# A change to a kernel

A Trainium2 kernel in raw Bass. Each change is traced through the code before it is run; then its result is given, and at the end why.

## The inputs

The reference program's inputs, by name, type and shape:

~~~text
x: float32 [3125, 128]
src: int32 [100000]
dst: int32 [100000]
edge_attr_16: float32 [100000, 16]
edge_attr_6: float32 [100000, 6]
L0_gnn_W: float32 [128, 128]
L0_gnn_a: float32 [4, 80]
L1_gnn_W_neigh: float32 [128, 128]
L1_gnn_b_neigh: float32 [128]
L1_gnn_W_self: float32 [128, 128]
L1_gnn_b_self: float32 [128]
L2_gnn_Wg: float32 [128, 128]
L2_gnn_Ws: float32 [128, 128]
L2_gnn_bg: float32 [128]
L2_gnn_W1: float32 [128, 512]
L2_gnn_b1: float32 [512]
L2_gnn_W2: float32 [512, 512]
L2_gnn_b2: float32 [512]
L2_gnn_W3: float32 [512, 128]
L2_gnn_b3: float32 [128]
L3_gnn_W: float32 [128, 128]
L3_gnn_b: float32 [128]
L3_gnn_We: float32 [6, 128]
L3_gnn_be: float32 [128]
~~~

## The kernel

This version passes the check below. Parts that the changes do not touch are left out, as marked.

~~~python
import concourse.bass as bass
from concourse import mybir
from contextlib import ExitStack
FP32 = mybir.dt.float32
BF16 = mybir.dt.bfloat16
FP16 = mybir.dt.float16
I32 = mybir.dt.int32
ALU = mybir.AluOpType
ACT = mybir.ActivationFunctionType
AX = mybir.AxisListType.X
ds = bass.ds
N = 3125
E = 100000
F = 128
HEADS, HF = 4, 32
EF0, EF3 = 16, 6
HID = 512
KH = HID // F
TS = 96
NT = -(-N // TS)
LAST = N - TS * (NT - 1)
NPAD = NT * TS
EP, EC = 125, 800
CH = 128
GR = 4
UN = 4
NBIN = 2 * NT
NC = -(-(E // CH + NBIN) // (GR * UN)) * GR * UN
NG = NC // GR
SLOTS = GR * UN
BANK = 512
DW = 3136
DB = [(b * BANK, min(BANK, DW - b * BANK)) for b in range(-(-DW // BANK))]
HB = 3
LOW = HB * BANK
HW_ = DW - LOW
BLOCKS = [64, 96, 160, 240, 240]
W = 16
R_DST, R_DC, R_SL, R_EA, R_E6 = 0, 1, 2, 3, 7
TW = F + HEADS
E6C = 3 * EF3
OCOL = TS + E6C
HCOL = 64
FAR = 20000.0
XS = 4096.0
ALPHA = 0.2
EPS = 1e-5
RNE = 12582912.0
AR = 4
BT = 4
NB = -(-NT // BT)
class Steps:
    def __init__(self, eng, sem):
        self.eng, self.sem, self.n, self.at = eng, sem, 0, 0
    def done(self, ins):
        ins.then_inc(self.sem, 1)
        self.n += 1
    def wait(self):
        self.eng.wait_ge(self.sem, self.at + self.n)
    def __call__(self, ins):
        self.done(ins)
        self.wait()
def gnn_stack(nc, x, src, dst, ea16, ea6, W0, a0, Wn, bn, Wsf, bs, Wg, Ws, bg, W1, b1, W2, b2, W3, b3, W4, b4, We, be, out):
    ctx = ExitStack()
    with ctx:
        def sb(name, shape, dt=FP32):
            return ctx.enter_context(nc.sbuf_tensor(name, shape, dt))
        def sem(name):
            return ctx.enter_context(nc.semaphore(name))
        def dram(name, shape, dt=FP32):
            return nc.dram_tensor(name, shape, dt, kind="Internal").ap()
# ... lines 72 to 76 left out
        arenaC = sb("arenaC", [128, 6 * EC + 500])
# ... lines 78 to 106 left out
        carry = sb("carry", [EP, NBIN])
        binsi = sb("binsi", [128, NBIN], I32)
        tmap = sb("tmap", [1, NG], I32)
        st = sb("st", [128, 3, NT])
        places = sb("places", [EP, 2, SLOTS], I32)
        rowid = sb("rowid", [128, 2, SLOTS], I32)
        smalls = sb("smalls", [128, 2, 48])
        ea16s = arenaA[0:EP, 0:EC * EF0]
        rec = arenaB[0:EP, :].rearrange("p (c w) -> p c w", w=W)
        recb = arenaB[0:EP, :].bitcast(BF16).rearrange("p (c w) -> p c w", w=2 * W)
        parts = [arenaC[0:EP, k * EC:(k + 1) * EC] for k in range(6)]
        srci, dsti = parts[0].bitcast(I32), parts[1].bitcast(I32)
        srcf, half, tidf, work, pos = parts[0], parts[1], parts[2], parts[3], parts[4]
        posi = parts[5].bitcast(I32)
        MB = max(BLOCKS)
# ... lines 122 to 129 left out
        HE = EC // 2 * EF3
        ysflat = ys[:, :, :].rearrange("p t f -> p (t f)")
        e6h = [ysflat[0:EP, 0:HE], esum[0:EP, 0:HE]]
        TP = 3
        TT = NT // TP
        tpiece = ysflat[0:TS, HE:HE + TT * TW].rearrange("p (t w) -> p t w", w=TW)
        SC = (NPAD - HE) // W
        PADS = -(-NC // SC)
# ... lines 138 to 144 left out
        recs = arenaA[:, :].rearrange("p (c w) -> p c w", w=W)
# ... lines 146 to 149 left out
        msg = arenaB[:, o:o + SLOTS * F].rearrange("p (s f) -> p s f", f=F); o += SLOTS * F
        gt = arenaB[:, o:o + SLOTS * TW].rearrange("p (s w) -> p s w", w=TW); o += SLOTS * TW
        assert o <= EC * W
        zerow = arenaC[:, 6 * EC - BANK:6 * EC]
        lut = arenaD[0:TS, 2 * NPAD - NC * 6:2 * NPAD].bitcast(BF16).rearrange("p (c h) -> p c h", h=12)
        o = 0
        stat = arenaC[:, o:o + UN * GR * 64].bitcast(BF16).rearrange("p (s f) -> p s f", f=128); o += UN * GR * 64
        statf = arenaC[:, o:o + UN * GR * TS].rearrange("p (s f) -> p s f", f=TS); o += UN * GR * TS
        dT = arenaC[0:TS, o:o + UN * GR * 64].bitcast(BF16).rearrange("p (s f) -> p s f", f=128); o += UN * GR * 64
        assert o <= 6 * EC
        ring = arenaB[0:TS, 0:AR * DW // 2].bitcast(FP16).rearrange("p (s d) -> p s d", s=AR)
        o = (AR + 1) * DW // 2
        ring0 = arenaB[0:TS, AR * DW // 2:o].bitcast(FP16)
        w1s = arenaB[:, o:o + HID]; o += HID
        w2s = arenaB[:, o:o + KH * HID].rearrange("p (k n) -> p k n", k=KH); o += KH * HID
        w3s = arenaB[:, o:o + KH * F].rearrange("p (k n) -> p k n", k=KH); o += KH * F
# ... lines 166 to 172 left out
        BW = BT * TS
        h0 = arenaC[:, 0:BW]
        h1 = arenaC[:, BW:BW * (1 + KH)].rearrange("p (k n) -> p k n", k=KH)
        h2 = arenaC[:, BW * (1 + KH):BW * (1 + 2 * KH)].rearrange("p (k n) -> p k n", k=KH)
        xr, yr = xs[0:TS, :, :], ys[0:TS, :, :]
        acc = [ctx.enter_context(nc.psum_tensor(f"acc{b}", [128, BANK], FP32)) for b in range(8)]
        psT = acc[7][0:TS, 0:256].bitcast(BF16).rearrange("p (j e) -> p j e", j=GR)
        psS = acc[7][:, 256:256 + GR * HEADS * 3]
        ld_ends, ld_x, ld_e16, ld_e6, ld_w, ld_w2, ld_w3 = (
            sem(n) for n in ("ld_ends", "ld_x", "ld_e16", "ld_e6", "ld_w", "ld_w2", "ld_w3"))
        pool_step, pool_passed, consts, sent_done, e6_split = (sem(n) for n in ("pool_step", "pool_passed", "consts", "sent_done", "e6_split"))
        prep_in, prep_out = sem("prep_in"), sem("prep_out")
        piece_ready, piece_done = sem("piece_ready"), sem("piece_done")
        ein_ready, eT_in, eT_out, el_in, el_out = (sem(n) for n in ("ein_ready", "eT_in", "eT_out", "el_in", "el_out"))
# ... lines 187 to 190 left out
        gathered = [sem(f"gathered{s}") for s in range(SLOTS)]
        stat_ready, statf_ready, turned, dT_ready = (sem(n) for n in ("stat_ready", "statf_ready", "turned", "dT_ready"))
        src_logits, looked, shifted, exped, msg_ready = (sem(n) for n in ("src_logits", "looked", "shifted", "exped", "msg_ready"))
        hot_ready, main_done, copied, six_out, six_zero, released = (
            sem(n) for n in ("hot_ready", "main_done", "copied", "six_out", "six_zero", "released"))
# ... lines 196 to 199 left out
        count_in = [sem(f"count_in{s}") for s in range(AR + 1)]
        elu_in, elu_exp, root_in, root_out, x_ready = (sem(n) for n in ("elu_in", "elu_exp", "root_in", "root_out", "x_ready"))
        xh_ready, halves_ready, xT_in, xT_ready = (sem(n) for n in ("xh_ready", "halves_ready", "xT_in", "xT_ready"))
        tile_used, neigh_out, deg_in, deg_out = (sem(n) for n in ("tile_used", "neigh_out", "deg_in", "deg_out"))
        blk_ready, blk_used, out_done = sem("blk_ready"), sem("blk_used"), sem("out_done")
        mlp_in, mlp_out = sem("mlp_in"), sem("mlp_out")
        TURNS = NG // UN
        def load_codes(eng, i, k):
            word = eng.value_load(tmap[0:1, ds(i * UN + k, 1)], min_val=1 << GR, max_val=((NBIN + 2) << GR) - 1)
            return word // (1 << GR), word % (1 << GR)
        def bit(ends, j):
            return ends // (1 << j) % 2
        def code_of(code, ends, j):
            for before in range(j):
                code = code + bit(ends, before)
            return code
        block = ctx.enter_context(nc.Block())
        @block.sync
        def _(sp):
# ... lines 219 to 225 left out
            for h in range(HEADS):
                for k in range(2):
                    sp.dma_start(ablk[HF * h:HF * h + HF, HEADS * (1 - k) + h:HEADS * (1 - k) + h + 1],
                                 a0[h:h + 1, HF * k:HF * k + HF].rearrange("a d -> d a"), allow_slow_non_contiguous=True).then_inc(ld_w, 16)
            for j in range(8):
                sp.dma_start(edgeblk[EF0 * j:EF0 * j + EF0, HEADS * j:HEADS * j + HEADS],
                             a0[:, 2 * HF:2 * HF + EF0].rearrange("h d -> d h"), allow_slow_non_contiguous=True).then_inc(ld_w, 16)
            for lo, hi in ((0, 112), (112, EP)):
                sp.dma_start(ea16s[lo:hi, :], ea16.rearrange("(p c) d -> p (c d)", p=EP)[lo:hi, :]).then_inc(ld_e16, 16)
# ... lines 235 to 241 left out
            for to, frm in ((wnT[:, :], Wn), (wsT[:, :], Wsf),
# ... lines 243 to 252 left out
                            (wext[OCOL + 1:OCOL + 2, :], be.rearrange("(a f) -> a f", a=1))):
                sp.dma_start(to, frm, allow_slow_non_contiguous=True).then_inc(ld_w2, 16)
            for k in range(TP):
                sp.wait_ge(piece_ready, k + 1)
                sp.dma_start(table[k * TT * TS:(k + 1) * TT * TS, :].rearrange("(t p) f -> p t f", p=TS),
                             tpiece).then_inc(piece_done, 16)
            for h in range(2):
                sp.wait_ge(scattered[h], 8 * EC)
            sp.dma_start(arenaA[:, :], records.rearrange("(p c) w -> p (c w)", c=NC)).then_inc(recs_in, 16)
            for h in range(2):
                sp.sem_inc(half_free[h], 1)
            with sp.Fori(0, NT) as t:
                for h, (lo, hi) in enumerate(((0, LOW), (LOW, DW))):
                    sp.wait_ge(half_out[h], t + 1)
                    sp.dma_start(counts[ds(t, 1), :, lo:hi].rearrange("t p d -> p (t d)"), stage[:, lo:hi]).then_inc(half_stored[h], 16)
                    sp.wait_ge(half_stored[h], t * 16 + 16)
                    sp.sem_inc(half_free[h], 1)
# ... lines 270 to 289 left out
        def _(pool):
# ... lines 291 to 315 left out
            pool.sem_inc(consts, 1)
            pool.wait_ge(ld_e6, 64)
            for k in range(2):
                e = e6h[k].rearrange("p (c d) -> p c d", d=EF3)
                to = recb[:, k * (EC // 2):(k + 1) * (EC // 2), :]
                for part in range(3):
                    at = 2 * R_E6 + EF3 * part
                    step(nc.gpsimd.tensor_copy(to[:, :, at:at + EF3], e))
                    if part < 2:
                        step(nc.gpsimd.tensor_tensor(e, e, to[:, :, at:at + EF3], ALU.subtract))
            pool.wait_ge(sent_done, 16 * PADS)
            HALF = SLOTS
            def scatter(i):
                for h in range(2):
                    c0 = i * (2 * HALF) + h * HALF
                    if not (isinstance(i, int) and i == 0):
                        pool.wait_ge(scattered[h], i * (16 * HALF))
                    step.done(nc.gpsimd.tensor_copy(places[:, h, :], posi[:, ds(c0, HALF)]))
                    step(nc.gpsimd.tensor_copy(batch[:, h, :, :], rec[:, ds(c0, HALF), :]))
                    pool.sem_inc(pool_passed, 1)
                    for s in range(HALF):
                        nc.gpsimd.indirect_dma_start(
                            out=records, out_offset=bass.IndirectOffsetOnAxis(ap=places[:, h, s:s + 1], axis=0),
                            in_=batch[:, h, s, :], in_offset=None).then_inc(scattered[h], 16)
            start = 0
            before = step.n
            for blk, cols in enumerate(BLOCKS):
                pool.wait_ge(ranked, blk + 1)
                pool.wait_ge(el_out, (start + cols) // 32)
                if start + cols == EC:
                    nc.gpsimd.iota(mf[:, 1, :], pattern=[[1, NC + 1]], base=0, channel_multiplier=0,
# ... lines 347 to 357 left out
            step.n = before + 2 * (EC // HALF)
            pool.wait_ge(recs_in, 16)
            pool.wait_ge(piece_done, 16 * TP)
            def row_ids(i, half):
                step(nc.gpsimd.tensor_copy(
                    rowid[:, half, :],
                    recs[:, ds(i * SLOTS, SLOTS), R_DST:R_DST + 1].rearrange("p c w -> p (c w)").bitcast(I32)))
                pool.sem_inc(pool_passed, 1)
            def gather(k, half):
                for s in range(k * GR, (k + 1) * GR):
                    nc.gpsimd.indirect_dma_start(
                        out=gt[:, s, :], out_offset=None, in_=table,
                        in_offset=bass.IndirectOffsetOnAxis(ap=rowid[:, half, s:s + 1], axis=0)).then_inc(gathered[s], 16)
            def gathers(i, half):
                row_ids(i, half)
                for k in range(UN):
                    pool.wait_ge(msg_ready, i * UN + (k + 1 - UN))
                    pool.sem_inc(pool_passed, 1)
                    gather(k, half)
            row_ids(0, 0)
            for k in range(UN):
                gather(k, 0)
            with pool.Fori(0, (TURNS - 1) // 2) as i:
                step.at = i * 2
                gathers(i * 2 + 1, 1)
                gathers(i * 2 + 2, 0)
            assert TURNS % 2 == 1
        @block.tensor
        def _(pe):
            pe.wait_ge(consts, 2)
            pe.wait_ge(ld_w, 16 * (1 + 2 * HEADS + 8))
            nc.tensor.transpose(acc[0][:, 0:F], w0s[:, :], ident[:, :]).then_inc(prep_in, 1)
            pe.wait_ge(prep_out, 1)
            nc.tensor.matmul(acc[1][:, 0:2 * HEADS], w0T[:, :], ablk[:, :], start=True, stop=True).then_inc(prep_in, 1)
            pe.wait_ge(ld_w2, 16 * 16)
            nc.tensor.transpose(acc[2][:, 0:F], wnT[:, :], ident[:, :]).then_inc(prep_in, 1)
# ... lines 394 to 396 left out
            def turn_x(q, first):
                if q == 8:
                    pe.wait_ge(xT_ready, first + 1)
                for t in range(q * BT, min(NT, q * BT + BT)):
                    last = nc.tensor.transpose(acc[q % 8][:, (t % BT) * TS:(t % BT + 1) * TS], xs[0:TS, t, :], ident[0:TS, 0:TS])
                last.then_inc(xT_in, 1)
# ... lines 403 to 411 left out
            nc.tensor.matmul(acc[4][0:EP, 0:NBIN], tril[0:EP, 0:EP], bins[0:EP, 0, :], start=True, stop=True)
            nc.tensor.matmul(acc[4][:, 128:128 + NBIN], ones[0:EP, :], bins[0:EP, 0, :], start=True, stop=True).then_inc(prefix_in, 1)
            def edge_logits(i):
                pe.wait_ge(ein_ready, i + 1)
                for k in range(4):
                    last = nc.tensor.transpose(acc[5][:, k * EP:(k + 1) * EP], ein[:, k * 128:(k + 1) * 128], ident[0:EP, 0:EP])
                last.then_inc(eT_in, 1)
                pe.wait_ge(eT_out, i + 1)
                for k in range(4):
                    last = nc.tensor.matmul(acc[6][0:EP, k * 32:(k + 1) * 32], eT[:, k * EP:(k + 1) * EP], edgeblk[:, :],
                                            start=True, stop=True)
                last.then_inc(el_in, 1)
# ... lines 424 to 436 left out
            pe.wait_ge(lut_act, 25)
            pe.wait_ge(el_out, EC // 32)
            pe.wait_ge(prep_out, 4 + NT)
            pe.wait_ge(offs_read, 1)
            pe.wait_ge(zero_ready, 1)
            for b in range(7):
                last = nc.tensor.matmul(acc[b][:, :], zerob[:, :], zerow[:, :].bitcast(BF16)[:, 0:BANK], start=True, stop=False, skip_group_check=True)
            def turn_stat(i, k):
                pe.wait_ge(stat_ready, i * UN + k + 1)
                if not (isinstance(i, int) and i * UN + k == 0):
                    pe.wait_ge(looked, i * UN + k)
                for j in range(GR):
                    last = nc.tensor.transpose(psT[:, j, :], stat[:, (k % UN) * GR + j, 0:TS], identb[:, :])
                last.then_inc(turned, 1)
            def look_up(i, k):
                pe.wait_ge(dT_ready, i * UN + k + 1)
                for j in range(GR):
                    c = (i * UN + k) * GR + j
                    last = nc.tensor.matmul(psS[:, j * 12:(j + 1) * 12], dT[:, (k % UN) * GR + j, :],
                                            lut[:, ds(c, 1), :].rearrange("p c h -> p (c h)"), start=True, stop=True)
                last.then_inc(src_logits, 1)
            def products(i, k, j, high):
                s = (k % UN) * GR + j
                pe.wait_ge(hot_ready, (i * UN + k) * GR + (j + 1))
                for b, (at, n) in enumerate(DB[HB:] if high else DB[:HB]):
                    nc.tensor.matmul(acc[b + HB * high][:, 0:n], stat[:, s, :], hot[k % 2 * GR + j][:, b * BANK:b * BANK + n],
                                     start=False, stop=False, skip_group_check=True)
                nc.tensor.matmul(acc[6][0:TS, HCOL:HCOL + F], statf[:, s, :], msg[:, s, :],
                                 start=False, stop=False, skip_group_check=True).then_inc(main_done, 1)
            def group(i, k, ahead, chunk):
                for j in range(GR):
                    chunk(j)
                    if ahead and j == 0:
                        turn_stat(i, k + 2)
                    if ahead and j == 1:
                        look_up(i, k + 2)
            def turn(i, last=False):
                for k in range(UN):
                    ahead = not (last and k + 2 >= UN)
                    pe.wait_ge(msg_ready, i * UN + k + 1)
                    pe.wait_ge(statf_ready, i * UN + k + 1)
                    code, ends = load_codes(pe, i, k)
                    with pe.If(ends % (1 << (GR - 1)) != 0):
                        def chunk(j):
                            own = code_of(code, ends, j)
                            pe.wait_ge(released, own)
                            with pe.If(own % 2 == 1):
                                products(i, k, j, 0)
                            with pe.Else():
                                products(i, k, j, 1)
                        group(i, k, ahead, chunk)
                    with pe.Else():
                        pe.wait_ge(released, code)
                        with pe.If(code % 2 == 1):
                            group(i, k, ahead, lambda j: products(i, k, j, 0))
                        with pe.Else():
                            group(i, k, ahead, lambda j: products(i, k, j, 1))
            for k in range(2):
                turn_stat(0, k)
                look_up(0, k)
            turn(0)
            with pe.Fori(1, TURNS - 1) as i:
                turn(i)
            turn(TURNS - 1, last=True)
# ... lines 501 to 515 left out
                def count_tile(k, tile, start):
                    for h, half in enumerate((xh, xl)):
                        for b, (at, n) in enumerate(DB):
                            last = nc.tensor.matmul(acc[b][:, 0:n], half[:, ds(k, 1), :].rearrange("p t f -> p (t f)"),
                                                    tile[:, at:at + n], start=start and h == 0, stop=False,
                                                    skip_group_check=True)
                    last.then_inc(tile_used, 1)
# ... lines 523 to 572 left out
        def _(act):
            act.wait_ge(prep_in, 1)
            nc.scalar.copy(w0T[:, :], acc[0][:, 0:F]).then_inc(prep_out, 1)
            act.wait_ge(prep_in, 2)
            nc.scalar.copy(wcat[:, 0:F], w0s[:, :])
            nc.scalar.copy(wcat[:, F:F + 2 * HEADS], acc[1][:, 0:2 * HEADS]).then_inc(prep_out, 1)
            act.wait_ge(prep_in, 4)
            nc.scalar.copy(wnT[:, :], acc[2][:, 0:F]).then_inc(prep_out, 1)
            nc.scalar.copy(wsT[:, :], acc[3][:, 0:F]).then_inc(prep_out, 1)
            def copy_xT(first):
                for q in range(NB):
                    n = min(NPAD - q * BW, BW)
                    act.wait_ge(xT_in, first + q + 1)
                    nc.scalar.copy(xT[:, q * BW:q * BW + n], acc[q % 8][:, 0:n]).then_inc(xT_ready, 1)
            copy_xT(0)
            for t in range(NT):
# ... lines 589 to 592 left out
                if t % TT == TT - 1:
                    ins.then_inc(piece_ready, 1)
                nc.scalar.copy(ssrc[:, t, :], acc[t % 4][0:TS, TW:TW + HEADS]).then_inc(prep_out, 1)
            act.wait_ge(ld_e16, 32)
            def edge_logits(i):
                nc.scalar.copy(ein[:, :], ea16s[:, ds(i * 512, 512)]).then_inc(ein_ready, 1)
                act.wait_ge(eT_in, i + 1)
                nc.scalar.copy(eT[:, :], acc[5][:, 0:4 * EP]).then_inc(eT_out, 1)
                act.wait_ge(el_in, i + 1)
                nc.scalar.copy(rec[:, ds(i * 32, 32), R_EA:R_EA + HEADS],
                               acc[6][0:EP, 0:128].rearrange("p (c h) -> p c h", h=HEADS)).then_inc(el_out, 1)
            with act.Fori(0, EC // 32) as i:
                edge_logits(i)
            def exp_group(i, k):
                act.wait_ge(shifted, i * UN + k + 1)
                nc.scalar.activation(smalls[:, k % 2, 16:32], smalls[:, k % 2, 0:16], ACT.Exp).then_inc(exped, 1)
            def copy_stat(i, k):
                act.wait_ge(turned, i * UN + k + 1)
                s = (k % UN) * GR
                nc.scalar.copy(dT[:, s:s + GR, :], psT[:, :, :]).then_inc(dT_ready, 1)
                if not (isinstance(i, int) and i * UN + k < UN):
                    act.wait_ge(main_done, (i * UN + k) * GR - (UN - 1) * GR)
                nc.scalar.copy(statf[:, s:s + GR, :], stat[:, s:s + GR, 0:TS]).then_inc(statf_ready, 1)
            def evacuate(code, high):
                banks = list(enumerate(DB))[HB:2 * HB] if high else list(enumerate(DB))[:HB]
                for b, (at, n) in banks:
                    last = nc.scalar.copy(stage[:, at:at + n], acc[b][0:TS, 0:n])
                last.then_inc(copied, 1)
                act.wait_ge(copied, code)
                for b, (at, n) in banks:
                    last = nc.scalar.copy(acc[b][0:TS, 0:n], zerow[0:TS, 0:n])
                last.then_inc(half_out[high], 1)
            def chunk_end(i, k, j, code):
                c = (i * UN + k) * GR + j
                order = nc.s_assert_within((code + 1) // 2, 1, NT,
                                           skip_runtime_bounds_check_because="only real bins have ends, and there are 2 NT")
                act.wait_ge(main_done, c + 1)
                with act.If(code % 2 == 1):
                    act.wait_ge(half_free[0], order)
                    evacuate(code, 0)
                with act.Else():
                    act.wait_ge(half_free[1], order)
                    nc.scalar.copy(stage[:, 2 * LOW:DW], acc[6][0:TS, 0:DW - 2 * LOW])
                    nc.scalar.copy(ys[0:TS, ds(order - 1, 1), :].rearrange("p t f -> p (t f)"), acc[6][0:TS, HCOL:HCOL + F]).then_inc(six_out, 1)
                    act.wait_ge(six_out, order)
                    nc.scalar.copy(acc[6][0:TS, 0:HCOL + F], zerow[0:TS, 0:HCOL + F]).then_inc(six_zero, 1)
                    act.wait_ge(six_zero, order)
                    act.wait_ge(half_out[0], order)
                    act.sem_inc(released, 1)
                    evacuate(code, 1)
                    act.wait_ge(half_out[1], order)
                    act.sem_inc(released, 1)
            def turn(i, last=False):
                for k in range(UN):
                    code, ends = load_codes(act, i, k)
                    if not (last and k + 1 >= UN):
                        exp_group(i, k + 1)
                    if not (last and k + 2 >= UN):
                        copy_stat(i, k + 2)
                    with act.If(ends != 0):
                        for j in range(GR):
                            with act.If(bit(ends, j) == 1):
                                chunk_end(i, k, j, code_of(code, ends, j))
            act.wait_ge(lut_pe, 1)
# ... lines 657 to 661 left out
                last = nc.scalar.copy(lut[:, (k % 2) * (NC // 2):(k % 2 + 1) * (NC // 2), k // 2], acc[k % 4][0:TS, 0:NC // 2])
                last.then_inc(lut_act, 1)
            act.wait_ge(lut_act, 25)
            act.sem_inc(lut_in, 1)
            act.wait_ge(maps_ready, 1)
            act.sem_inc(released, 2)
            copy_stat(0, 0)
            exp_group(0, 0)
            copy_stat(0, 1)
            turn(0)
            with act.Fori(1, TURNS - 1) as i:
                turn(i)
            turn(TURNS - 1, last=True)
            act.wait_ge(main_done, NC)
            for b, (at, n) in enumerate(DB):
                last = nc.scalar.copy(esum[TS:128, at:at + n], acc[b][TS:128, 0:n])
            last.then_inc(esum_ready, 1)
            act.wait_ge(elu_in, 1)
            nc.scalar.activation(scr, scr, ACT.Exp).then_inc(elu_exp, 1)
            for lay in range(4):
                act.wait_ge(root_in, lay + 1)
# ... lines 683 to 706 left out
        def _(dve):
            step = Steps(dve, dve_step)
            V = nc.vector
# ... lines 710 to 722 left out
            dve.wait_ge(consts, 2)
            step.wait()
            for t in range(NT):
                step(V.scalar_tensor_tensor(pos, tidf, binid[0:EP, t:t + 1], half, ALU.is_equal, ALU.mult,
# ... lines 727 to 786 left out
            step(V.tensor_scalar(mf[:, 2, 0:NC], mf[:, 1, 0:NC], endc[:, 0:1], None, ALU.is_ge))
            dve.wait_ge(el_out, EC // 32)
            V.scalar_tensor_tensor(inTile, mf[:, 1, 0:NC], endc[:, 1:2], mf[:, 2, 0:NC], ALU.is_lt, ALU.mult).then_inc(lut_in, 1)
            for b in range(NBIN):
                step(V.scalar_tensor_tensor(mf[0:1, 0, :], mf[0:1, 1, :], bins[0:1, 4, b:b + 1], mf[0:1, 0, :], ALU.is_ge, ALU.add))
# ... lines 792 to 800 left out
            step(V.memset(stat[:, :, :], 0.0))
            V.memset(stat[:, :, OCOL:OCOL + 2], 1.0).then_inc(maps_ready, 1)
            dve.wait_ge(maps_ready, 1)
            dve.wait_ge(consts, 3)
            dve.wait_ge(recs_in, 16)
            V.memset(zerow[:, :], 0.0).then_inc(zero_ready, 1)
            def stat_tiles(i, k):
                s = (k % UN) * GR
                if not (isinstance(i, int) and i * UN + k < UN):
                    dve.wait_ge(main_done, (i * UN + k) * GR - (UN - 1) * GR)
                V.tensor_tensor(stat[:, s:s + GR, 0:TS],
                                iotas[:, :].rearrange("p (a f) -> p a f", a=1).to_broadcast([128, GR, TS]),
                                recs[:, ds((i * UN + k) * GR, GR), R_SL:R_SL + 1].to_broadcast([128, GR, TS]), ALU.is_equal)
            def stat_features(i, k):
                s = (k % UN) * GR
                V.tensor_copy(stat[:, s:s + GR, TS:OCOL],
                              recsb[:, ds((i * UN + k) * GR, GR), 2 * R_E6:2 * R_E6 + E6C]).then_inc(stat_ready, 1)
            def one_hot(i, k, j):
                c = (i * UN + k) * GR + j
                if not (isinstance(i, int) and c < 2 * GR):
                    dve.wait_ge(main_done, c - (2 * GR - 1))
                V.tensor_scalar(hot[k % 2 * GR + j], iotad[:, :], recs[:, ds(c, 1), R_DC:R_DC + 1].rearrange("p c w -> p (c w)"),
                                None, ALU.is_equal).then_inc(hot_ready, 1)
            PER_TURN = 7 * UN
            def attention(i, k, hots=False, stats=False):
                s = (k % UN) * GR
                z, e = smalls[:, k % 2, 0:16], smalls[:, k % 2, 16:32]
                m, n = smalls[:, k % 2, 32:36], smalls[:, k % 2, 36:40]
                z3, e3 = z.rearrange("p (j h) -> p j h", h=HEADS), e.rearrange("p (j h) -> p j h", h=HEADS)
                over = [v.rearrange("p (j a) -> p j a", a=1).to_broadcast([128, GR, HEADS]) for v in (m, n)]
                dve.wait_ge(src_logits, i * UN + k + 1)
                V.tensor_reduce(z, psS[:, :].rearrange("p (a b) -> p a b", b=3), AX, ALU.add).then_inc(looked, 1)
                if hots:
                    one_hot(i, k - 1, 0)
                dve.wait_ge(looked, i * UN + k + 1)
                step.done(V.tensor_tensor(z3, z3, recs[:, ds((i * UN + k) * GR, GR), R_EA:R_EA + HEADS], ALU.add))
                if hots:
                    one_hot(i, k - 1, 1)
                step.wait()
                for j in range(GR):
                    dve.wait_ge(gathered[s + j], (i + k // UN) * 16 + 16)
                step.done(V.tensor_tensor(z3, z3, gt[:, s:s + GR, F:TW], ALU.add))
                if stats:
                    stat_tiles(i, k + 2)
                step.wait()
                step.done(V.scalar_tensor_tensor(z, z, ALPHA, z, ALU.mult, ALU.max))
                if stats:
                    stat_features(i, k + 2)
                step.wait()
                step(V.tensor_reduce(m, z3, AX, ALU.max))
                V.tensor_tensor(z3, z3, over[0], ALU.subtract).then_inc(shifted, 1)
                if hots:
                    one_hot(i, k - 1, 2)
                dve.wait_ge(exped, i * UN + k + 1)
                step.done(V.tensor_reduce(n, e3, AX, ALU.add))
                if hots:
                    one_hot(i, k - 1, 3)
                step.wait()
                step(V.reciprocal(n, n))
                step(V.tensor_tensor(e3, e3, over[1], ALU.mult))
                if not (isinstance(i, int) and i * UN + k < UN):
                    dve.wait_ge(main_done, (i * UN + k) * GR - (UN - 1) * GR)
                to = msg[:, s:s + GR, :].rearrange("p j (h d) -> p j h d", h=HEADS)
                frm = gt[:, s:s + GR, 0:F].rearrange("p j (h d) -> p j h d", h=HEADS)
                at4 = e3.rearrange("p j (h a) -> p j h a", a=1).to_broadcast([128, GR, HEADS, HF])
                V.tensor_tensor(to, frm, at4, ALU.mult).then_inc(msg_ready, 1)
            def turn(i, last=False):
                for k in range(UN):
                    if last and k + 1 >= UN:
                        for j in range(GR):
                            one_hot(i, k, j)
                    else:
                        attention(i, k + 1, hots=True, stats=not (last and k + 3 >= UN))
            for k in range(3):
                stat_tiles(0, k)
                stat_features(0, k)
            attention(0, 0)
            turn(0)
            before = step.n
            with dve.Fori(1, TURNS - 1) as i:
# ... lines 881 to 896 left out
            def wide(v):
                return v.rearrange("p (t a) -> p t a", a=1).to_broadcast([TS, NT, F])
            def norm():
                step(V.tensor_reduce(st[0:TS, 0, :], yr, AX, ALU.add))
                step(V.tensor_scalar(st[0:TS, 0, :], st[0:TS, 0, :], -1.0 / F, None, ALU.mult))
                step(V.tensor_tensor(xr, yr, wide(st[0:TS, 0, :]), ALU.add))
                step(V.tensor_tensor(yr, xr, xr, ALU.mult))
                step(V.tensor_reduce(st[0:TS, 0, :], yr, AX, ALU.add))
                V.tensor_scalar(st[0:TS, 0, :], st[0:TS, 0, :], 1.0 / F, EPS, ALU.mult, ALU.add).then_inc(root_in, 1)
            for lay in range(4):
                norm()
                dve.wait_ge(root_out, lay + 1)
                step(V.reciprocal(st[0:TS, 2, :], st[0:TS, 1, :]))
                V.tensor_tensor(xr, xr, wide(st[0:TS, 2, :]), ALU.mult).then_inc(x_ready, 1)
                if lay == 3:
                    break
                dve.wait_ge(x_ready, lay + 1)
                dve.wait_ge(xh_ready, lay + 1)
                V.scalar_tensor_tensor(xl, xr, XS, xh, ALU.mult, ALU.subtract).then_inc(halves_ready, 1)
                if lay == 0:
                    dve.wait_ge(deg_in, 1)
# ... lines 918 to 922 left out
                if lay == 1:
                    dve.wait_ge(tile_used, NT * 2)
                    for b, (at, n) in enumerate(DB):
                        V.scalar_tensor_tensor(neT[:, at:at + n], acc[b][:, 0:n], 1.0 / XS, rdeg[:, at:at + n],
                                               ALU.mult, ALU.mult).then_inc(neigh_out, 1)
                for q in range(NB):
                    n = min(NT - q * BT, BT)
# ... lines 930 to 932 left out
                    if lay < 2:
                        V.tensor_tensor(yb, ps, xb, ALU.add).then_inc(blk_used, 1)
                    else:
                        V.scalar_tensor_tensor(yb, ps, 0.0, xb, ALU.max, ALU.add).then_inc(blk_used, 1)
                dve.wait_ge(blk_used, NB * (lay + 1))
    return nc
_INS = ['x', 'src', 'dst', 'edge_attr_16', 'edge_attr_6', 'L0_gnn_W', 'L0_gnn_a', 'L1_gnn_W_neigh', 'L1_gnn_b_neigh',
        'L1_gnn_W_self', 'L1_gnn_b_self', 'L2_gnn_Wg', 'L2_gnn_Ws', 'L2_gnn_bg', 'L2_gnn_W1', 'L2_gnn_b1', 'L2_gnn_W2',
        'L2_gnn_b2', 'L2_gnn_W3', 'L2_gnn_b3', 'L3_gnn_W', 'L3_gnn_b', 'L3_gnn_We', 'L3_gnn_be']
def kernel(**inputs):
# ... lines 943 to 948 left out
    for name in _INS:
        a = _np.ascontiguousarray(inputs[name])
        arrays[f"in_{name}"] = a
        args.append(nc.dram_tensor(f"in_{name}", a.shape, _mybir.dt.from_np(a.dtype), kind="ExternalInput").ap())
    args.append(nc.dram_tensor("out", (N, F), FP32, kind="ExternalOutput").ap())
# ... lines 954 to 957 left out
~~~

## The check

Each version is built for the chip and then run in the instruction-level simulator with its race detector on. The run must end, and the outputs must be finite and agree with the reference within bounds. A version can fail by a data race, a semaphore race, a deadlock, NaN or inf, wrong values, a read of memory that it has not written, or a refusal by the build. The simulator fills memory that was never written with NaN and refuses most reads of bytes that still belong to an earlier tile. The race detector takes semaphore waits and drains, with what follows from them, as order. Queue order serves between TensorE's matmuls and transposes, except in the row-tile case below; on another engine it does not order a compute instruction's write after an earlier compute instruction's read, whatever the distance. It also counts as data races, when nothing orders them, two engines on one PSUM bank and 32-partition quadrant, reads included; two matmuls from different row tiles of one tiling mode into one bank and quadrant; and two Pool instructions in which different Q7 cores both read or both write the same 16 partitions, the cores being counted from each operand's start partition. A wait on an engine's compute instruction covers its earlier compute instructions. Most reads of SBUF or PSUM bytes last written under another tensor's name are refused, padding included.

## Change 1, to the kernel above

~~~diff
--- before.py
+++ after.py
@@ -23,11 +23,13 @@
 EP, EC = 125, 800
 CH = 128
 GR = 4
-UN = 4
+UN = 8
+RG = 4
 NBIN = 2 * NT
-NC = -(-(E // CH + NBIN) // (GR * UN)) * GR * UN
+NC = -(-(E // CH + NBIN) // (GR * RG)) * GR * RG
 NG = NC // GR
-SLOTS = GR * UN
+TURNS = -(-NG // UN)
+SLOTS = GR * RG
 BANK = 512
 DW = 3136
 DB = [(b * BANK, min(BANK, DW - b * BANK)) for b in range(-(-DW // BANK))]
@@ -110,7 +112,7 @@
         st = sb("st", [128, 3, NT])
         places = sb("places", [EP, 2, SLOTS], I32)
         rowid = sb("rowid", [128, 2, SLOTS], I32)
-        smalls = sb("smalls", [128, 2, 48])
+        smalls = sb("smalls", [128, 2, 80])
         ea16s = arenaA[0:EP, 0:EC * EF0]
         rec = arenaB[0:EP, :].rearrange("p (c w) -> p c w", w=W)
         recb = arenaB[0:EP, :].bitcast(BF16).rearrange("p (c w) -> p c w", w=2 * W)
@@ -154,9 +156,9 @@
         lut = arenaD[0:TS, 2 * NPAD - NC * 6:2 * NPAD].bitcast(BF16).rearrange("p (c h) -> p c h", h=12)
         o = 0
         stat = arenaC[:, o:o + UN * GR * 64].bitcast(BF16).rearrange("p (s f) -> p s f", f=128); o += UN * GR * 64
-        statf = arenaC[:, o:o + UN * GR * TS].rearrange("p (s f) -> p s f", f=TS); o += UN * GR * TS
-        dT = arenaC[0:TS, o:o + UN * GR * 64].bitcast(BF16).rearrange("p (s f) -> p s f", f=128); o += UN * GR * 64
-        assert o <= 6 * EC
+        statf = arenaC[:, o:o + SLOTS * TS].rearrange("p (s f) -> p s f", f=TS); o += SLOTS * TS
+        dT = arenaC[0:TS, o:o + 2 * GR * 64].bitcast(BF16).rearrange("p (s f) -> p s f", f=128); o += 2 * GR * 64
+        assert o <= 6 * EC - BANK
         ring = arenaB[0:TS, 0:AR * DW // 2].bitcast(FP16).rearrange("p (s d) -> p s d", s=AR)
         o = (AR + 1) * DW // 2
         ring0 = arenaB[0:TS, AR * DW // 2:o].bitcast(FP16)
@@ -177,7 +179,7 @@
         xr, yr = xs[0:TS, :, :], ys[0:TS, :, :]
         acc = [ctx.enter_context(nc.psum_tensor(f"acc{b}", [128, BANK], FP32)) for b in range(8)]
         psT = acc[7][0:TS, 0:256].bitcast(BF16).rearrange("p (j e) -> p j e", j=GR)
-        psS = acc[7][:, 256:256 + GR * HEADS * 3]
+        psS = acc[7][:, 256:256 + 2 * GR * HEADS * 3]
         ld_ends, ld_x, ld_e16, ld_e6, ld_w, ld_w2, ld_w3 = (
             sem(n) for n in ("ld_ends", "ld_x", "ld_e16", "ld_e6", "ld_w", "ld_w2", "ld_w3"))
         pool_step, pool_passed, consts, sent_done, e6_split = (sem(n) for n in ("pool_step", "pool_passed", "consts", "sent_done", "e6_split"))
@@ -203,7 +205,8 @@
         tile_used, neigh_out, deg_in, deg_out = (sem(n) for n in ("tile_used", "neigh_out", "deg_in", "deg_out"))
         blk_ready, blk_used, out_done = sem("blk_ready"), sem("blk_used"), sem("out_done")
         mlp_in, mlp_out = sem("mlp_in"), sem("mlp_out")
-        TURNS = NG // UN
+        def groups(last):
+            return NG - (TURNS - 1) * UN if last else UN
         def load_codes(eng, i, k):
             word = eng.value_load(tmap[0:1, ds(i * UN + k, 1)], min_val=1 << GR, max_val=((NBIN + 2) << GR) - 1)
             return word // (1 << GR), word % (1 << GR)
@@ -370,18 +373,18 @@
                         in_offset=bass.IndirectOffsetOnAxis(ap=rowid[:, half, s:s + 1], axis=0)).then_inc(gathered[s], 16)
             def gathers(i, half):
                 row_ids(i, half)
-                for k in range(UN):
-                    pool.wait_ge(msg_ready, i * UN + (k + 1 - UN))
+                for k in range(RG):
+                    pool.wait_ge(msg_ready, i * RG + (k + 1 - RG))
                     pool.sem_inc(pool_passed, 1)
                     gather(k, half)
             row_ids(0, 0)
-            for k in range(UN):
+            for k in range(RG):
                 gather(k, 0)
-            with pool.Fori(0, (TURNS - 1) // 2) as i:
+            with pool.Fori(0, (NG // RG - 1) // 2) as i:
                 step.at = i * 2
                 gathers(i * 2 + 1, 1)
                 gathers(i * 2 + 2, 0)
-            assert TURNS % 2 == 1
+            assert NG // RG % 2 == 1
         @block.tensor
         def _(pe):
             pe.wait_ge(consts, 2)
@@ -443,8 +446,8 @@
                 last = nc.tensor.matmul(acc[b][:, :], zerob[:, :], zerow[:, :].bitcast(BF16)[:, 0:BANK], start=True, stop=False, skip_group_check=True)
             def turn_stat(i, k):
                 pe.wait_ge(stat_ready, i * UN + k + 1)
-                if not (isinstance(i, int) and i * UN + k == 0):
-                    pe.wait_ge(looked, i * UN + k)
+                if k % 2 == 0 and not (isinstance(i, int) and i * UN + k == 0):
+                    pe.wait_ge(looked, i * (UN // 2) + k // 2)
                 for j in range(GR):
                     last = nc.tensor.transpose(psT[:, j, :], stat[:, (k % UN) * GR + j, 0:TS], identb[:, :])
                 last.then_inc(turned, 1)
@@ -452,7 +455,8 @@
                 pe.wait_ge(dT_ready, i * UN + k + 1)
                 for j in range(GR):
                     c = (i * UN + k) * GR + j
-                    last = nc.tensor.matmul(psS[:, j * 12:(j + 1) * 12], dT[:, (k % UN) * GR + j, :],
+                    at = (k % 2) * GR + j
+                    last = nc.tensor.matmul(psS[:, at * 12:(at + 1) * 12], dT[:, at, :],
                                             lut[:, ds(c, 1), :].rearrange("p c h -> p (c h)"), start=True, stop=True)
                 last.then_inc(src_logits, 1)
             def products(i, k, j, high):
@@ -461,18 +465,19 @@
                 for b, (at, n) in enumerate(DB[HB:] if high else DB[:HB]):
                     nc.tensor.matmul(acc[b + HB * high][:, 0:n], stat[:, s, :], hot[k % 2 * GR + j][:, b * BANK:b * BANK + n],
                                      start=False, stop=False, skip_group_check=True)
-                nc.tensor.matmul(acc[6][0:TS, HCOL:HCOL + F], statf[:, s, :], msg[:, s, :],
+                ring_slot = (k % RG) * GR + j
+                nc.tensor.matmul(acc[6][0:TS, HCOL:HCOL + F], statf[:, ring_slot, :], msg[:, ring_slot, :],
                                  start=False, stop=False, skip_group_check=True).then_inc(main_done, 1)
             def group(i, k, ahead, chunk):
                 for j in range(GR):
                     chunk(j)
-                    if ahead and j == 0:
-                        turn_stat(i, k + 2)
                     if ahead and j == 1:
-                        look_up(i, k + 2)
+                        turn_stat(i, k + 4)
+                    if ahead and j == 3:
+                        look_up(i, k + 4)
             def turn(i, last=False):
-                for k in range(UN):
-                    ahead = not (last and k + 2 >= UN)
+                for k in range(groups(last)):
+                    ahead = not (last and k + 4 >= groups(last))
                     pe.wait_ge(msg_ready, i * UN + k + 1)
                     pe.wait_ge(statf_ready, i * UN + k + 1)
                     code, ends = load_codes(pe, i, k)
@@ -491,7 +496,7 @@
                             group(i, k, ahead, lambda j: products(i, k, j, 0))
                         with pe.Else():
                             group(i, k, ahead, lambda j: products(i, k, j, 1))
-            for k in range(2):
+            for k in range(4):
                 turn_stat(0, k)
                 look_up(0, k)
             turn(0)
@@ -603,16 +608,20 @@
                                acc[6][0:EP, 0:128].rearrange("p (c h) -> p c h", h=HEADS)).then_inc(el_out, 1)
             with act.Fori(0, EC // 32) as i:
                 edge_logits(i)
-            def exp_group(i, k):
-                act.wait_ge(shifted, i * UN + k + 1)
-                nc.scalar.activation(smalls[:, k % 2, 16:32], smalls[:, k % 2, 0:16], ACT.Exp).then_inc(exped, 1)
+            def exp_pair(i, k):
+                at = (k // 2) % 2
+                act.wait_ge(shifted, i * (UN // 2) + k // 2 + 1)
+                nc.scalar.activation(smalls[:, at, 32:64], smalls[:, at, 0:32], ACT.Exp).then_inc(exped, 1)
+            def copy_turned(i, k):
+                act.wait_ge(turned, i * UN + k + 1)
+                s = (k % 2) * GR
+                nc.scalar.copy(dT[:, s:s + GR, :], psT[:, :, :]).then_inc(dT_ready, 1)
             def copy_stat(i, k):
-                act.wait_ge(turned, i * UN + k + 1)
-                s = (k % UN) * GR
-                nc.scalar.copy(dT[:, s:s + GR, :], psT[:, :, :]).then_inc(dT_ready, 1)
-                if not (isinstance(i, int) and i * UN + k < UN):
-                    act.wait_ge(main_done, (i * UN + k) * GR - (UN - 1) * GR)
-                nc.scalar.copy(statf[:, s:s + GR, :], stat[:, s:s + GR, 0:TS]).then_inc(statf_ready, 1)
+                act.wait_ge(stat_ready, i * UN + k + 1)
+                if not (isinstance(i, int) and i * UN + k < RG):
+                    act.wait_ge(main_done, (i * UN + k) * GR - (RG - 1) * GR)
+                to, frm = (k % RG) * GR, (k % UN) * GR
+                nc.scalar.copy(statf[:, to:to + GR, :], stat[:, frm:frm + GR, 0:TS]).then_inc(statf_ready, 1)
             def evacuate(code, high):
                 banks = list(enumerate(DB))[HB:2 * HB] if high else list(enumerate(DB))[:HB]
                 for b, (at, n) in banks:
@@ -643,11 +652,13 @@
                     act.wait_ge(half_out[1], order)
                     act.sem_inc(released, 1)
             def turn(i, last=False):
-                for k in range(UN):
+                for k in range(groups(last)):
                     code, ends = load_codes(act, i, k)
-                    if not (last and k + 1 >= UN):
-                        exp_group(i, k + 1)
-                    if not (last and k + 2 >= UN):
+                    if k % 2 == 0 and not (last and k + 2 >= groups(last)):
+                        exp_pair(i, k + 2)
+                    if not (last and k + 4 >= groups(last)):
+                        copy_turned(i, k + 4)
+                    if not (last and k + 2 >= groups(last)):
                         copy_stat(i, k + 2)
                     with act.If(ends != 0):
                         for j in range(GR):
@@ -665,9 +676,12 @@
             act.sem_inc(lut_in, 1)
             act.wait_ge(maps_ready, 1)
             act.sem_inc(released, 2)
-            copy_stat(0, 0)
-            exp_group(0, 0)
-            copy_stat(0, 1)
+            for k in range(4):
+                copy_turned(0, k)
+                if k == 1:
+                    exp_pair(0, 0)
+            for k in range(2):
+                copy_stat(0, k)
             turn(0)
             with act.Fori(1, TURNS - 1) as i:
                 turn(i)
@@ -821,25 +835,25 @@
                     dve.wait_ge(main_done, c - (2 * GR - 1))
                 V.tensor_scalar(hot[k % 2 * GR + j], iotad[:, :], recs[:, ds(c, 1), R_DC:R_DC + 1].rearrange("p c w -> p (c w)"),
                                 None, ALU.is_equal).then_inc(hot_ready, 1)
-            PER_TURN = 7 * UN
+            PER_TURN = 7 * (UN // 2)
             def attention(i, k, hots=False, stats=False):
-                s = (k % UN) * GR
-                z, e = smalls[:, k % 2, 0:16], smalls[:, k % 2, 16:32]
-                m, n = smalls[:, k % 2, 32:36], smalls[:, k % 2, 36:40]
+                s, at = (k % RG) * GR, (k // 2) % 2
+                z, e = smalls[:, at, 0:32], smalls[:, at, 32:64]
+                m, n = smalls[:, at, 64:72], smalls[:, at, 72:80]
                 z3, e3 = z.rearrange("p (j h) -> p j h", h=HEADS), e.rearrange("p (j h) -> p j h", h=HEADS)
-                over = [v.rearrange("p (j a) -> p j a", a=1).to_broadcast([128, GR, HEADS]) for v in (m, n)]
-                dve.wait_ge(src_logits, i * UN + k + 1)
+                over = [v.rearrange("p (j a) -> p j a", a=1).to_broadcast([128, 2 * GR, HEADS]) for v in (m, n)]
+                dve.wait_ge(src_logits, i * UN + k + 2)
                 V.tensor_reduce(z, psS[:, :].rearrange("p (a b) -> p a b", b=3), AX, ALU.add).then_inc(looked, 1)
                 if hots:
-                    one_hot(i, k - 1, 0)
-                dve.wait_ge(looked, i * UN + k + 1)
-                step.done(V.tensor_tensor(z3, z3, recs[:, ds((i * UN + k) * GR, GR), R_EA:R_EA + HEADS], ALU.add))
+                    one_hot(i, k - 2, 0)
+                dve.wait_ge(looked, i * (UN // 2) + k // 2 + 1)
+                step.done(V.tensor_tensor(z3, z3, recs[:, ds((i * UN + k) * GR, 2 * GR), R_EA:R_EA + HEADS], ALU.add))
                 if hots:
-                    one_hot(i, k - 1, 1)
+                    one_hot(i, k - 2, 1)
                 step.wait()
-                for j in range(GR):
-                    dve.wait_ge(gathered[s + j], (i + k // UN) * 16 + 16)
-                step.done(V.tensor_tensor(z3, z3, gt[:, s:s + GR, F:TW], ALU.add))
+                for j in range(2 * GR):
+                    dve.wait_ge(gathered[s + j], i * (16 * UN // RG) + 16 * (k // RG + 1))
+                step.done(V.tensor_tensor(z3, z3, gt[:, s:s + 2 * GR, F:TW], ALU.add))
                 if stats:
                     stat_tiles(i, k + 2)
                 step.wait()
@@ -847,31 +861,45 @@
                 if stats:
                     stat_features(i, k + 2)
                 step.wait()
-                step(V.tensor_reduce(m, z3, AX, ALU.max))
+                step.done(V.tensor_reduce(m, z3, AX, ALU.max))
+                if hots:
+                    one_hot(i, k - 2, 2)
+                step.wait()
                 V.tensor_tensor(z3, z3, over[0], ALU.subtract).then_inc(shifted, 1)
                 if hots:
-                    one_hot(i, k - 1, 2)
-                dve.wait_ge(exped, i * UN + k + 1)
+                    one_hot(i, k - 2, 3)
+                if stats:
+                    stat_tiles(i, k + 3)
+                dve.wait_ge(exped, i * (UN // 2) + k // 2 + 1)
                 step.done(V.tensor_reduce(n, e3, AX, ALU.add))
+                if stats:
+                    stat_features(i, k + 3)
+                step.wait()
+                step.done(V.reciprocal(n, n))
                 if hots:
-                    one_hot(i, k - 1, 3)
+                    one_hot(i, k - 1, 0)
                 step.wait()
-                step(V.reciprocal(n, n))
-                step(V.tensor_tensor(e3, e3, over[1], ALU.mult))
-                if not (isinstance(i, int) and i * UN + k < UN):
-                    dve.wait_ge(main_done, (i * UN + k) * GR - (UN - 1) * GR)
-                to = msg[:, s:s + GR, :].rearrange("p j (h d) -> p j h d", h=HEADS)
-                frm = gt[:, s:s + GR, 0:F].rearrange("p j (h d) -> p j h d", h=HEADS)
-                at4 = e3.rearrange("p j (h a) -> p j h a", a=1).to_broadcast([128, GR, HEADS, HF])
-                V.tensor_tensor(to, frm, at4, ALU.mult).then_inc(msg_ready, 1)
+                step.done(V.tensor_tensor(e3, e3, over[1], ALU.mult))
+                if hots:
+                    one_hot(i, k - 1, 1)
+                step.wait()
+                for h in range(2):
+                    if not (isinstance(i, int) and i * UN + k < RG):
+                        dve.wait_ge(main_done, (i * UN + k + h) * GR - (RG - 1) * GR)
+                    own = slice(s + h * GR, s + (h + 1) * GR)
+                    at4 = e3[:, h * GR:(h + 1) * GR, :].rearrange("p j (h a) -> p j h a", a=1).to_broadcast([128, GR, HEADS, HF])
+                    V.tensor_tensor(msg[:, own, :].rearrange("p j (h d) -> p j h d", h=HEADS),
+                                    gt[:, own, 0:F].rearrange("p j (h d) -> p j h d", h=HEADS), at4, ALU.mult).then_inc(msg_ready, 1)
+                    if hots:
+                        one_hot(i, k - 1, 2 + h)
             def turn(i, last=False):
-                for k in range(UN):
-                    if last and k + 1 >= UN:
-                        for j in range(GR):
-                            one_hot(i, k, j)
+                for k in range(0, groups(last), 2):
+                    if last and k + 2 >= groups(last):
+                        for j in range(2 * GR):
+                            one_hot(i, k + j // GR, j % GR)
                     else:
-                        attention(i, k + 1, hots=True, stats=not (last and k + 3 >= UN))
-            for k in range(3):
+                        attention(i, k + 2, hots=True, stats=not (last and k + 4 >= groups(last)))
+            for k in range(4):
                 stat_tiles(0, k)
                 stat_features(0, k)
             attention(0, 0)
~~~

### Trace

1. The diff, hunk by hunk.
   - Constants: `UN` 4→8, new `RG = 4`, and `NC`/`SLOTS` now formed from `RG`; `TURNS` becomes a ceiling.
   - `smalls` grows from 48 to 80 columns.
   - arenaC: `stat` has 32 slots, `statf` 16, `dT` 8, with a new assert.
   - `psS` in bank 7 doubles to 96 columns.
   - `groups(last)` is added.
   - Pool loops count by `RG`.
   - PE: `turn_stat` waits on `looked` for even k only. `look_up` uses two slots. `products` uses a ring slot. `group` issues `turn_stat(k+4)` after chunk 1 and `look_up(k+4)` after chunk 3. The prologue covers 4 groups.
   - ACT: `exp_pair`, `copy_turned` and `copy_stat` are split, with a new turn order and prologue.
   - DVE: attention works on pairs, one-hots are redistributed, stats run 2 and 3 ahead, and `PER_TURN` is 28.

2. Counts. NT = 33 and NBIN = 66. 781+66 = 847, rounded up to 16 gives NC = 848 and NG = 212. TURNS = 27, and `groups(True)` = 212 − 208 = 4. `NG // RG` = 53 is odd, so the assert holds. Pool runs 26 trips of two gathers after the first, which makes 53. In DVE turn 25, stats reach 200+11 = 211, the last group. Turn 26 does attention(26,2), then one-hots for groups 2 and 3. These counts close.

3. Space in arenaC, in words: 2048 + 1536 + 512 = 4096 ≤ 4288, where `zerow` begins. `psS` ends at column 352 of 512. `smalls` uses 32+32+8+8 = 80. All fit.

4. Does bank 7 collide? The Trainium skill's page on PSUM makes two engines in one bank and quadrant an error, reads included.
   - DVE reads `psS` after `src_logits` ≥ q+2, that is after look_up(q+1).
   - The next PE write there is turn_stat(q+2), which is even and waits `looked` ≥ (q+2)/2.
   - For an odd group, turn_stat(q+1) follows look_up(q), which waited `dT_ready` ≥ q+1, so the ACT read is over. DVE is not reading, because it needs q+2 logits.
   - `start=True` on the second group's logits clears bits, not the first group's data.
   
   The bank is serialized.

5. Is `dT` with two group slots enough? copy_turned(g) overwrites the slot read by look_up(g−2). It waits `turned` ≥ g+1, and turn_stat(g) stands behind look_up(g−1) on PE, so the wait covers the earlier read. It is ordered.

6. `stat` slot reuse: for group 10, stat_tiles waits `main_done` ≥ 40−28 = 12, so groups 0..2 are done. ACT's read of group 2 ended before `statf_ready` 3, which PE waited for ahead of group 2's products. `statf` and `msg` keep a depth of four groups and wait `main_done` ≥ (g−3)·4. Both close.

7. DVE counters: each attention does logits add, gather add, leaky, max, sum, reciprocal and multiply. That is seven, and four pairs make 28. `gathered` at k=8 of turn 0 asks for 16·3 = 48, the third gather of that slot. The exp slot of pair p is rewritten at pair p+2, after `exped` was waited on. It holds.

8. Can the new placement in `group` stall against ACT? PE in group g issues chunk 0, chunk 1, then `turn_stat(i, k + 4)`. ACT in step g runs `copy_turned(i, k + 4)`, which starts with `act.wait_ge(turned, i * UN + k + 1)`, so `turned` ≥ g+5. Only after it does ACT reach `chunk_end` for any chunk of group g. So ACT cannot serve an end in group g before PE has passed chunk 1 of group g. Does chunk 1 ever need such an end?

9. Released values. ACT starts with `act.sem_inc(released, 2)`. An odd code's end adds nothing. An even code's end adds two, the first after bank 6 is cleared. So before the end of even code e, `released` = 2 + (e/2 − 1)·2 = e. In the group where code e ends at j = 0, `ends` has bit 0 set, and PE takes the branch `ends % (1 << (GR - 1)) != 0`. There chunk 1 has own = code_of(code, ends, 1) = e+1 and runs `pe.wait_ge(released, own)`. That needs e+1, while only e is present.

10. The circle then is:
    - PE waits at chunk 1 for `released` ≥ e+1.
    - That increment is in chunk_end(g, 0) on ACT.
    - ACT is held in copy_turned(g+4) for `turned` ≥ g+5.
    - That increment is turn_stat(g+4), behind chunk 1 on PE.
    
    Could `turned` be ahead by some other path? The prologue issues groups 0..3 only, and each later one comes once per group from `group`, so after group g−1 the count is g+4, one short. No path breaks the circle. Before the change, turn_stat stood after chunk 0, whose own code depends only on ends in earlier groups, so the same ACT order was safe.

11. Does the data place an even end at j = 0? A source tile holds about 96·32 = 3072 edges. If the destinations were spread evenly, the low half (1536 of 3125 destinations) would get about 1510 and the high half about 1562. These would be 12 or 13 chunks each, about 25 a tile, which agrees with NC = 848. The high ends therefore move by about one chunk modulo 4 per tile, with random shifts, so over 33 tiles every residue is visited. For instance, 25 chunks in tile 0 put the end at chunk 24, j = 0 of group 6. `ahead` is false only in the last four groups, so nearly all ends are exposed. At least one such end is practically certain.

12. Other waits, for comparison. exp_pair(g+2) on ACT needs attention(g+2) through `shifted`. Its logits come from look_up(g+3) in PE group g−1, and its one-hots ahead of `shifted` wait on chunks of group g−2 at most, so that one has no circle. copy_stat(g+2) needs groups up to g−2 done. Only the turned/released pair closes.

13. Weighing. No unordered access was found in bank 7, `dT`, `stat`, `statf` or `msg`. The build sees runtime conditions, so the stall belongs to the run rather than to a space or operand refusal. The forecast is that PE and ACT stop for ever at the first high-half bin ending in chunk 0 of a group, because `turn_stat(i, k + 4)` moved behind chunk 1 while ACT still demands it before `chunk_end`.

Verdict before the run: it deadlocks (chance of passing: 4 in 100).

### Result

The version deadlocked.

~~~text
DeadlockException: Deadlock detected!
simulate(): machine quiescent with 7 timeline(s) still parked — deadlock:
  Core 0: PE waits for ACT, ACT waits for PE.
  The program has branches, so an instruction said to be still to come may never run.
  Core 0: PE is stuck at I-4750 (RegisterAlu, just before kernel.py:466): released (Sem160) is 4 and must be >= 5. ACT I-10319 (EventSemaphore, just before kernel.py:628) adds 1 on each pass of its loop, and ACT is stuck in that loop at I-11380; 95 more instructions would add to it.
  Core 0: ACT is stuck at I-11380 (TensorCopy, kernel.py:618): turned (Sem148) is 16 and must be >= 17. PE I-3302 (Matmult, kernel.py:452) adds 1 on each pass of its loop, and PE is stuck in that loop at I-4750; 23 more instructions would add to it.
  Core 0: SP is stuck at I-17442 (FusedRegOps, just before kernel.py:270): out_high (Sem162) is 1 and must be >= 2. ACT I-10326 (TensorCopy, kernel.py:632) adds 1 on each pass of its loop, and ACT is stuck in that loop at I-11380; 47 more instructions would add to it.
  Core 0: DVE is stuck at I-16991 (TensorReduce, kernel.py:846): src_logits (Sem150) is 16 and must be >= 18. PE I-3405 (Matmult, kernel.py:459) adds 1 on each pass of its loop, and PE is stuck in that loop at I-4750; 23 more instructions would add to it.
  Core 0: PL is stuck at I-1281 (EventSemaphore, just before kernel.py:371): msg_ready (Sem154) is 16 and must be >= 17. DVE I-16525 (TensorTensor, kernel.py:891) adds 1 on each pass of its loop, and DVE is stuck in that loop at I-16991; 9 more instructions would add to it.
~~~

## Trying a fix

Step 10 found this circle. The numbers are its g = 12 and e = 4: PE wants `released` ≥ 5 and has 4; ACT wants `turned` ≥ 17 and has 16. `turn_stat(i, k + 4)` must precede chunk 1; moving it alone keeps ACT's order.

~~~diff
--- before.py
+++ after.py
@@ -472,5 +472,5 @@
                 for j in range(GR):
                     chunk(j)
-                    if ahead and j == 1:
+                    if ahead and j == 0:
                         turn_stat(i, k + 4)
                     if ahead and j == 3:
~~~

Chunk 0 needs only ends of earlier groups, so `turned` reaches g+5 before PE can wait for an end in group g. For even g, the earlier `turn_stat` needs stats and `looked` from attention(g+2), whose logits come from group g−1 and whose one-hots need no chunk of group g. For odd g, attention(g+1) already supplies the stats. Bank 7 keeps its order. The left-out loop end on DVE, which likely uses `PER_TURN`, remains the main risk. Chance of passing: 88 in 100.

The patched version passed the check.

The run confirms that the circle is gone and that the loop end, for which the forecast guessed at left-out lines, passes; the patched version was not run on a chip. The patch cures the fault and gives up only the one-chunk delay of `turn_stat`. The cause's "must precede chunk 1" holds for ACT's present order. Moving `copy_turned` behind the `chunk_end` loop is another place by the code, untested.

## Why change 1 failed

A wait that an end in the same group can hold must not stand before a signal that ACT needs to reach that end. In the original, `if ahead and j == 0:` put `turn_stat` ahead of every such wait. The semaphore rule is in the code. A chip would hang too (not run): the Trainium skill's page on debugging hangs lists unsatisfiable semaphore waits as a cause.

The trace in hindsight. The forecast was right, by the real cause; steps 8 to 10 decided it. Step 11 rested on an estimate of the edge data. Its "for instance" of 25 chunks in tile 0 was an example: the run passed code 2 and stopped over code 4, whose end is chunk 48. The result settles the doubt whether such an end occurs. The patched version supports steps 4 to 7 and 12 as far as the checker goes.

To carry over. When a signal is moved later among conditional waits on one engine, list what the other engine must receive before it can release those waits, and test each case where the release falls due in a chunk of the group that stands before the moved signal, the very first chunk included.
